# A change to a kernel

A Trainium2 kernel in Tile for eight cores. Each change is traced through the code before it is run; then its result is given, and at the end why.

## The reference

~~~python
import numpy as np
import jax
import jax.numpy as jnp
def _softmax(x, axis=-1):
    return jax.nn.softmax(x, axis=axis)
def _gelu(x):
    return jax.nn.gelu(x, approximate=True)
def _silu(x):
    return jax.nn.silu(x)
def _sigmoid(x):
    return jax.nn.sigmoid(x)
def _layernorm(x, axis=-1, eps=1e-05):
    m = jnp.mean(x, axis=axis, keepdims=True)
    v = jnp.var(x, axis=axis, keepdims=True)
    return (x - m) / jnp.sqrt(v + eps)
def _scatter_add(tgt, idx, src, axis=0):
    return tgt.at[idx].add(src)
def _segment_sum(src, seg, n):
    return jax.ops.segment_sum(src, seg, n)
kernel_name = 'mk_flamingo_gated_d1_seqx_r4_c52141'
def setup_float32(seed: int=0):
    np.random.seed(seed)
    _w = jnp.asarray
    def _rec_inputs():
        import jax
        import jax.numpy as jnp
        _rk = jax.random.key(0)
        x = 7.22e-05 + 1 * jax.random.normal(jax.random.fold_in(_rk, 1), (8, 256, 512), jnp.float32)
        _lenS = 256 - jax.random.randint(jax.random.fold_in(_rk, 7), (8,), 0, max(1, 256 // 4) + 1, jnp.int32)
        _lenS2 = 256 - jax.random.randint(jax.random.fold_in(_rk, 8), (8,), 0, max(1, 256 // 4) + 1, jnp.int32)
        _ctx_512P = jax.random.normal(jax.random.fold_in(_rk, 11), (8, 16, 128), jnp.float32)
        _ctx_512c = jax.random.dirichlet(jax.random.fold_in(_rk, 511), 0.3 * jnp.ones((16,), jnp.float32), (8, 256))
        _ctx_512t = jnp.einsum('bsk,bkd->bsd', _ctx_512c, _ctx_512P)
        _ctx_512t = _ctx_512t * jax.lax.rsqrt(jnp.mean(jnp.square(_ctx_512t)) + 1e-12) * 0.953939
        ctx_512 = -0.000514642 + 1.00011 * (_ctx_512t + 0.3 * jax.random.normal(jax.random.fold_in(_rk, 611), (8, 256, 128), jnp.float32))
        _g = jax.random.normal(jax.random.fold_in(_rk, 9001), (2, 1), jnp.float32)
        _g = jnp.sign(_g) * jnp.maximum(jnp.abs(_g), 1.0) + (_g == 0) * 1.0
        g_xattn = _g[0]
        g_ffn = _g[1]
        return (x, ctx_512, g_xattn, g_ffn)
    x, ctx_512, g_xattn, g_ffn = _rec_inputs()
    def _L0_xattn_setup():
        import jax, jax.numpy as jnp
        import numpy as np
        import math
        NUM_Q_HEADS = 32
        NUM_KV_HEADS = 8
        key = jax.random.key(0)
        k1, k2, k3 = jax.random.split(key, 3)
        B, S, E = (2, 512, 512)
        kv_E = NUM_KV_HEADS * (E // NUM_Q_HEADS)
        q = jax.random.normal(k1, (B, S, E), dtype=jnp.float32)
        k = jax.random.normal(k2, (B, S, kv_E), dtype=jnp.float32)
        v = jax.random.normal(k3, (B, S, kv_E), dtype=jnp.float32)
        return {'q': q, 'k': k, 'v': v}
    _L0_xattn_all = _L0_xattn_setup()
    _L0_xattn_in = {k: v for k, v in _L0_xattn_all.items() if k in ()}
    del _L0_xattn_all
    def _L0_ffn_setup():
        import jax, jax.numpy as jnp
        import numpy as np
        HIDDEN = 512
        INTER = 1408
        B, S = (2, 512)
        def _ternary(key, shape):
            return jax.random.randint(key, shape, -1, 2).astype(jnp.float32)
        key = jax.random.key(0)
        ks = jax.random.split(key, 7)
        x = jax.random.normal(ks[0], (B, S, HIDDEN), dtype=jnp.float32)
        gate_w = _ternary(ks[1], (INTER, HIDDEN))
        up_w = _ternary(ks[2], (INTER, HIDDEN))
        down_w = _ternary(ks[3], (HIDDEN, INTER))
        gate_s = jax.random.uniform(ks[4], (INTER,), minval=0.01, maxval=0.1, dtype=jnp.float32)
        up_s = jax.random.uniform(ks[5], (INTER,), minval=0.01, maxval=0.1, dtype=jnp.float32)
        down_s = jax.random.uniform(ks[6], (HIDDEN,), minval=0.01, maxval=0.1, dtype=jnp.float32)
        return {'x': x, 'gate_w': gate_w, 'up_w': up_w, 'down_w': down_w, 'gate_s': gate_s, 'up_s': up_s, 'down_s': down_s}
    _L0_ffn_all = _L0_ffn_setup()
    _L0_ffn_in = {k: v for k, v in _L0_ffn_all.items() if k in ('gate_w', 'up_w', 'down_w', 'gate_s', 'up_s', 'down_s')}
    del _L0_ffn_all
    return {'x': x, 'ctx_512': ctx_512, 'g_xattn': g_xattn, 'g_ffn': g_ffn, 'L0_ffn_gate_w': _L0_ffn_in['gate_w'], 'L0_ffn_up_w': _L0_ffn_in['up_w'], 'L0_ffn_down_w': _L0_ffn_in['down_w'], 'L0_ffn_gate_s': _L0_ffn_in['gate_s'], 'L0_ffn_up_s': _L0_ffn_in['up_s'], 'L0_ffn_down_s': _L0_ffn_in['down_s']}
def reference_float32(x, ctx_512, g_xattn, g_ffn, L0_ffn_gate_w, L0_ffn_up_w, L0_ffn_down_w, L0_ffn_gate_s, L0_ffn_up_s, L0_ffn_down_s):
    import jax
    import jax.numpy as jnp
    def _L0_xattn_ref(q, k, v):
        import jax, jax.numpy as jnp
        import numpy as np
        import math
        NUM_Q_HEADS = 32
        NUM_KV_HEADS = 8
        B, S, E = q.shape
        H, KV = (NUM_Q_HEADS, NUM_KV_HEADS)
        D = E // H
        G = H // KV
        scale = math.sqrt(D)
        qh = q.reshape(B, S, KV, G, D).transpose(0, 2, 3, 1, 4)
        kh = k.reshape(B, S, KV, D).transpose(0, 2, 1, 3)
        vh = v.reshape(B, S, KV, D).transpose(0, 2, 1, 3)
        scores = jnp.einsum('bkgsd,bktd->bkgst', qh, kh) / scale
        weights = jax.nn.softmax(scores, axis=-1)
        out = jnp.einsum('bkgst,bktd->bkgsd', weights, vh)
        return out.transpose(0, 3, 1, 2, 4).reshape(B, S, E)
    def _L0_ffn_ref(x, gate_w, up_w, down_w, gate_s, up_s, down_s):
        import jax, jax.numpy as jnp
        import numpy as np
        HIDDEN = 512
        INTER = 1408
        B, S = (2, 512)
        def _ternary(key, shape):
            return jax.random.randint(key, shape, -1, 2).astype(jnp.float32)
        b, s, h = x.shape
        xf = x.reshape(b * s, h)
        g = jnp.einsum('th,ih->ti', xf, gate_w) * gate_s
        u = jnp.einsum('th,ih->ti', xf, up_w) * up_s
        hdn = jax.nn.silu(g) * u
        out = jnp.einsum('ti,hi->th', hdn, down_w) * down_s
        return out.reshape(b, s, -1)
    x = x + jnp.tanh(g_xattn[0]) * _L0_xattn_ref(_layernorm(x, axis=-1), ctx_512, ctx_512)
    x = x + jnp.tanh(g_ffn[0]) * _L0_ffn_ref(_layernorm(x, axis=-1), L0_ffn_gate_w, L0_ffn_up_w, L0_ffn_down_w, L0_ffn_gate_s, L0_ffn_up_s, L0_ffn_down_s)
    return x
_drawn_inputs = setup_float32
def setup_float32(seed=0):
    import zlib
    import numpy as np
    out = dict(_drawn_inputs(seed))
    spreads = {}
    factors = {}
    for name, (base, spread) in spreads.items():
        noise = np.random.default_rng([zlib.crc32(name.encode()), seed]).standard_normal(out[name].shape)
        drawn = base * np.exp(spread * noise) if base else spread * noise
        out[name] = jnp.asarray(drawn.astype(out[name].dtype))
    for name, factor in factors.items():
        out[name] = (out[name] * factor).astype(out[name].dtype)
    return out
def setup_inputs():
    return {k: jnp.asarray(v).astype(jnp.bfloat16) for k, v in setup_float32(0).items()}
def reference(**inputs):
    out = reference_float32(**{k: v.astype(jnp.float32) for k, v in inputs.items()})
    return jax.tree.map(lambda v: v.astype(jnp.bfloat16), out)
~~~

## The kernel

This version passes the check below.

~~~python
import concourse.bass as bass
from concourse import mybir
from concourse.libnrt import (
    PhysicalAddress,
    get_dma_mask_from_physical,
    logical_to_physical_core_id,
)
F32 = mybir.dt.float32
BF16 = mybir.dt.bfloat16
ALU = mybir.AluOpType
AF = mybir.ActivationFunctionType
ENG = mybir.EngineType
BRANCH = (ENG.PE, ENG.Activation, ENG.DVE, ENG.Pool, ENG.SP)
N_CORES = 8
GROUPS = [list(range(N_CORES))]
EPS = 1e-5
NT = 11
K_NORM2 = 170.0
def input_shard_spec():
    cores = ("core_a", "core_b", "hbm")
    return {
        "x": (cores, None, None),
        "ctx_512": (cores, None, None),
    }
def kernel(tc, ins, outs):
    nc = tc.nc
    x, ctx = ins["x"], ins["ctx_512"]
    gw, uw, dw = ins["L0_ffn_gate_w"], ins["L0_ffn_up_w"], ins["L0_ffn_down_w"]
    gs, us, ds = ins["L0_ffn_gate_s"], ins["L0_ffn_up_s"], ins["L0_ffn_down_s"]
    out = outs[0]
    with (
        tc.tile_pool(name="one", bufs=1) as one,
        tc.tile_pool(name="work", bufs=2) as work,
        tc.tile_pool(name="small", bufs=4) as small,
        tc.tile_pool(name="pp", bufs=3) as pp,
        tc.tile_pool(name="psc", bufs=2, space=bass.MemoryType.PSUM) as psc,
        tc.tile_pool(name="pgu", bufs=2, space=bass.MemoryType.PSUM) as pgu,
        tc.tile_pool(name="pm", bufs=2, space=bass.MemoryType.PSUM) as pm,
    ):
        x_sb = one.tile([128, 2, 512], BF16, name="x_sb")
        ctx_sb = one.tile([128, 2, 8, 16], BF16, name="ctx_sb")
        s_rows = one.tile([2 * NT, 128], BF16, name="s_rows")
        s_col = one.tile([128, 2 * NT], F32, name="s_col")
        h_col = one.tile([128, NT], F32, name="h_col")
        c_col = one.tile([128, NT], F32, name="c_col")
        ds_row = one.tile([128, 512], BF16, name="ds_row")
        ds_tg = one.tile([128, 512], BF16, name="ds_tg")
        g_t = one.tile([128, 4, NT * 128], BF16, name="g_t")
        u_t = one.tile([128, 4, NT * 128], BF16, name="u_t")
        d_t = one.tile([128, NT, 512], BF16, name="d_t")
        d_s = one.tile([128, NT, 512], BF16, name="d_s")
        g_in = one.tile([128, 2], BF16, name="g_in")
        tg_x = one.tile([128, 1], F32, name="tg_x")
        sq = one.tile([128, 16, 16], F32, name="sq")
        norm2 = one.tile([128, 16], F32, name="norm2")
        too_long = one.tile([128, 16], BF16, name="too_long")
        flag = one.tile([1, 1], mybir.dt.int32, name="flag")
        tg = one.tile([128, 2], F32, name="tg")
        ones = one.tile([128, 128], BF16, name="ones")
        ident = one.tile([128, 128], BF16, name="ident")
        neg_half = one.tile([128, 1], F32, name="neg_half")
        v_aug = one.tile([128, 2, 8, 17], BF16, name="v_aug")
        knat = one.tile([128, 2, 4 * 144], BF16, name="knat")
        km = one.tile([128, 4, 2, 128], BF16, name="km")
        recv = [
            one.tile([128, 8, n], BF16, name=f"recv{i}") for i, n in enumerate((512, 256, 256))
        ]
        class LayerNorm:
            def __init__(self, name, chunks):
                self.name, self.chunks = name, chunks
                self.st = small.tile([128, chunks, 6], F32, name=f"st_{name}", tag="st")
            def stats(self, i, src):
                nc.vector.bn_stats(self.st[:, i], src)
            def aggregate(self):
                self.mv = small.tile([128, 2], F32, name=f"mv_{self.name}", tag="mv")
                self.ve = small.tile([128, 1], F32, name=f"ve_{self.name}", tag="ve")
                nc.vector.bn_aggr(self.mv[:], self.st[:])
                nc.vector.tensor_scalar(self.ve[:], self.mv[:, 1:2], EPS, None, ALU.add)
            def rstd(self):
                self.rs = small.tile([128, 1], F32, name=f"rs_{self.name}", tag="rs")
                nc.gpsimd.tensor_tensor(self.rs[:], self.ve[:], neg_half[:], ALU.pow)
            def apply(self, dst, src):
                nc.vector.tensor_scalar(
                    dst, src, self.mv[:, 0:1], self.rs[:, 0:1], ALU.subtract, ALU.mult
                )
        kps, qt = {}, {}
        def bank(shape, dtype, name):
            whole = pm.tile([128, 512 if dtype == F32 else 1024], dtype, name=name, tag="m")
            n = 1
            for d in shape[1:]:
                n *= d
            flat = whole[0 : shape[0], 0:n]
            if len(shape) == 2:
                return flat
            dims = "abc"[: len(shape) - 1]
            sizes = {d: e for d, e in zip(dims[1:], shape[2:])}
            return flat.rearrange(f"p ({' '.join(dims)}) -> p {' '.join(dims)}", **sizes)
        def keys_transposed(half):
            kps[half] = bank([128, 2, 2, 128], BF16, f"kps{half}")
            for j in range(2):
                for t in range(2):
                    lo = 128 * (2 * half + j)
                    nc.tensor.transpose(kps[half][:, j, t], knat[:, t, lo : lo + 128], ident[:])
        spare, sc_of, p_of, pv_of, x1_of, ln_of = {}, {}, {}, {}, {}, {}
        def unit(i):
            return i // 8, (i % 8) // 2, i % 2
        def scores(i):
            s, j, t = unit(i)
            sc_of[i] = psc.tile([128, 2, 4, 128], F32, name=f"sc{i}", tag="sc")
            for h in range(2):
                rows = slice(64 * h, 64 * (h + 1))
                nc.tensor.matmul(
                    sc_of[i][:, h], lhsT=km[rows, j, t], rhs=qt[s][rows], start=True, stop=True
                )
        def exponent(i):
            p_of[i] = pp.tile([128, 2, 4, 128], BF16, name=f"p{i}", tag="p")
            nc.scalar.activation(p_of[i][:], sc_of[i][:], AF.Exp, scale=0.25)
        def values(i):
            s, j, t = unit(i)
            if t == 0:
                both = bank([128, 512], F32, f"pv{s}{j}")
                pv_of[s, j] = both[:, 0:136].rearrange("p (n e) -> p n e", e=17)
                spare[s, j] = both[:, 256:512].rearrange("p (n e) -> p n e", e=128)
            for h in range(2):
                for g in range(4):
                    nc.tensor.matmul(
                        pv_of[s, j][:, 4 * h + g], lhsT=p_of[i][:, h, g],
                        rhs=v_aug[:, t, j + 4 * h], start=t == 0 and h == 0 and g == 0,
                        stop=t == 1, skip_group_check=True,
                    )
        def pair(t, j):
            return t.rearrange("p (h j e) -> p h j e", h=2, j=4)[:, :, j]
        def finalize(s, j):
            pv = pv_of[s, j]
            if j == 0:
                x1_of[s] = one.tile([128, 512], F32, name=f"x1_{s}")
                ln_of[s] = LayerNorm(f"f{s}", 8)
            rec = small.tile([128, 8, 1], F32, name=f"rec{s}{j}", tag="rec")
            nc.vector.reciprocal(rec[:], pv[:, :, 16:17])
            at = work.tile([128, 8, 16], F32, name=f"at{s}{j}", tag="at")
            nc.vector.tensor_tensor(
                at[:], pv[:, :, 0:16], rec[:].to_broadcast([128, 8, 16]), ALU.mult
            )
            nc.vector.scalar_tensor_tensor(
                pair(x1_of[s][:], j), at[:].rearrange("p (h g) d -> p h (g d)", h=2), tg_x[:],
                pair(x_sb[:, s], j), ALU.mult, ALU.add,
            )
            pair_stats(s, j)
        def pair_stats(s, j):
            for h in range(2):
                ln_of[s].stats(2 * j + h, pair(x1_of[s][:], j)[:, h])
        def subtract_max():
            q_half = one.tile([128, 2, 2, 4, 128], BF16, name="q_half")
            nc.vector.memset(q_half[:], 0.0)
            for s in range(2):
                for h in range(2):
                    rows = slice(64 * h, 64 * (h + 1))
                    nc.vector.tensor_copy(q_half[rows, s, h], qt[s][rows])
            pv = pv_of[1, 0][:, 0:2]
            with tc.For_i(0, 4, name="pairs") as j:
                for s, h, g0 in [(s, h, g0) for s in range(2) for h in range(2) for g0 in (0, 2)]:
                    sn = pgu.tile([128, 2, 256], F32, name=f"sn{s}{h}{g0}", tag="gu")
                    for n in range(2):
                        nc.tensor.matmul(
                            sn[:, n], lhsT=q_half[:, s, h, g0 + n],
                            rhs=km[:, bass.ds(j, 1)].rearrange("p c t k -> p (c t k)"),
                            start=True, stop=True,
                        )
                    top = small.tile([128, 2], F32, name=f"top{s}{h}{g0}", tag="top")
                    nc.vector.tensor_reduce(
                        out=top[:], in_=sn[:], axis=mybir.AxisListType.X, op=ALU.max
                    )
                    bias = small.tile([128, 2], F32, name=f"bias{s}{h}{g0}", tag="bias")
                    nc.vector.tensor_scalar(bias[:], top[:], -0.25, None, ALU.mult)
                    pn = work.tile([128, 2, 256], BF16, name=f"pn{s}{h}{g0}", tag="pn")
                    for n in range(2):
                        nc.scalar.activation(
                            pn[:, n], sn[:, n], AF.Exp, bias=bias[:, n : n + 1], scale=0.25
                        )
                    pt_ps = pgu.tile([128, 2, 2, 128], BF16, name=f"pt_ps{s}{h}{g0}", tag="gu")
                    for n in range(2):
                        for t in range(2):
                            nc.tensor.transpose(
                                pt_ps[:, n, t], pn[:, n, 128 * t : 128 * (t + 1)], ident[:]
                            )
                    pt = work.tile([128, 2, 2, 128], BF16, name=f"pt{s}{h}{g0}", tag="pt")
                    nc.vector.tensor_copy(pt[:], pt_ps[:])
                    for n in range(2):
                        for t in range(2):
                            nc.tensor.matmul(
                                pv[:, n], lhsT=pt[:, n, t],
                                rhs=v_aug[:, t, bass.ds(j + 4 * h, 1)].rearrange("p c e -> p (c e)"),
                                start=t == 0, stop=t == 1,
                            )
                    rec = small.tile([128, 2, 1], F32, name=f"recx{s}{h}{g0}", tag="recx")
                    nc.vector.reciprocal(rec[:], pv[:, :, 16:17])
                    at = work.tile([128, 2, 16], F32, name=f"atx{s}{h}{g0}", tag="atx")
                    nc.vector.tensor_tensor(
                        at[:], pv[:, :, 0:16], rec[:].to_broadcast([128, 2, 16]), ALU.mult
                    )
                    cols = x_sb[:, s, bass.ds(64 * j + (256 * h + 16 * g0), 32)]
                    nc.vector.scalar_tensor_tensor(
                        cols, at[:].rearrange("p h d -> p (h d)"), tg[:, 0:1], cols,
                        ALU.mult, ALU.add,
                    )
            for i in (11, 12):
                nc.scalar.activation(
                    sc_of[i][:].rearrange("p h g q -> p (h g q)"),
                    x_sb[:].rearrange("p s e -> p (s e)"), AF.Copy, scale=0.0,
                )
            nc.vector.memset(qt[1][:], 0.0)
            nc.vector.memset(tg_x[:], 0.0)
            nc.vector.memset(pv_of[1, 0], 1.0)
            nc.vector.memset(pv_of[1, 1], 1.0)
            for j in range(4):
                nc.vector.tensor_copy(pair(x1_of[0][:], j), pair(x_sb[:, 0], j))
                pair_stats(0, j)
        zq = {}
        def queries_apply(s):
            zq[s] = work.tile([128, 4, 8, 16], BF16, name=f"zq{s}", tag="zq")
            src = x_sb[:, s].rearrange("p (c g d) -> p c g d", c=8, g=4)
            dst = zq[s][:].rearrange("p g c d -> p c g d")
            for g in (slice(0, 2), slice(2, 4)) if s == 0 else (slice(0, 4),):
                lns[s].apply(dst[:, :, g], src[:, :, g])
        def queries_transpose(s):
            qt[s] = one.tile([128, 4, 128], BF16, name=f"qt{s}")
            n = 2 if s == 0 else 4
            for g0 in range(0, 4, n):
                ps = pgu.tile([128, n, 128], BF16, name=f"qps{s}{g0}", tag="gu")
                for g in range(n):
                    nc.tensor.transpose(
                        ps[:, g], zq[s][:, g0 + g].rearrange("p c d -> p (c d)"), ident[:]
                    )
                nc.vector.tensor_copy(qt[s][:, g0 : g0 + n], ps[:])
        with tc.manual_schedule():
            nc.sync.dma_start(out=x_sb[:, 0], in_=x[0, 0:128, :])
            nc.scalar.dma_start(
                out=ctx_sb[:], in_=ctx[0].rearrange("(t p) (k d) -> p t k d", p=128, d=16)
            )
            nc.vector.memset(ones[:], 1.0)
            nc.vector.memset(neg_half[:], -0.5)
            nc.sync.dma_start(out=x_sb[:, 1], in_=x[0, 128:256, :])
            warm = small.tile([128, 1], F32, name="warm", tag="warm")
            nc.scalar.activation(warm[:], neg_half[:], AF.Exp)
            for i in range(3):
                lo, hi = 512 * i, min(512 * (i + 1), NT * 128)
                k0, k1 = 4 * i, min(4 * (i + 1), NT)
                nc.sync.dma_start_transpose(
                    out=d_t[:, k0:k1], in_=dw[:, 128 * k0 : 128 * k1]
                )
                for src, dst in ((gw, g_t), (uw, u_t)):
                    nc.sync.dma_start_transpose(out=dst[:, :, lo:hi], in_=src[lo:hi, :])
            nc.gpsimd.affine_select(
                out=ident[:], in_=ones[:], pattern=[[-1, 128]], compare_op=ALU.is_equal,
                fill=0.0, base=0, channel_multiplier=1,
            )
            for i, name in enumerate(("g_xattn", "g_ffn")):
                nc.gpsimd.dma_start(
                    out=g_in[:, i : i + 1],
                    in_=ins[name][:].unsqueeze(0).to_broadcast([128, 1]),
                )
            nc.gpsimd.dma_start(out=ds_row[:], in_=ds[:].unsqueeze(0).to_broadcast([128, 512]))
            for w, src in enumerate((gs, us)):
                nc.gpsimd.dma_start(
                    out=s_rows[NT * w : NT * (w + 1), :],
                    in_=src.rearrange("(k p) -> k p", p=128),
                )
            nc.vector.memset(knat[:], 0.0)
            nc.vector.memset(v_aug[:, :, :, 16:17], 1.0)
            heat = psc.tile([128, 4, 128], F32, name="heat", tag="sc")
            def warm_up(n, to, start):
                nc.tensor.matmul(
                    to, lhsT=ones[:], rhs=ones[:].unsqueeze(1).to_broadcast([128, n, 128]),
                    start=start, stop=True, skip_group_check=not start,
                )
            for i in range(7):
                warm_up(4, heat[:], True)
            lns = [LayerNorm(f"q{s}", 1) for s in range(2)]
            lns[0].stats(0, x_sb[:, 0])
            for h in range(2):
                nc.vector.tensor_copy(
                    knat[:].rearrange("p t (j e) -> p t j e", e=144)[:, :, :, 64 * h : 64 * h + 16],
                    ctx_sb[:, :, 4 * h : 4 * h + 4],
                )
            lns[0].aggregate()
            lns[0].rstd()
            nc.gpsimd.tensor_copy(v_aug[:, :, :, 0:16], ctx_sb[:])
            for half in range(2):
                keys_transposed(half)
                nc.scalar.copy(km[:, 2 * half : 2 * half + 2], kps[half])
            warm_up(2, heat[:, 0:2], True)
            queries_apply(0)
            queries_transpose(0)
            scores(0)
            exponent(0)
            scores(1)
            nc.scalar.activation(tg[:], g_in[:], AF.Tanh)
            nc.gpsimd.tensor_copy(tg_x[:], tg[:, 0:1])
            nc.gpsimd.tensor_tensor(
                sq[:], ctx_sb[:].rearrange("p t k d -> p (t k) d"),
                ctx_sb[:].rearrange("p t k d -> p (t k) d"), ALU.mult,
            )
            lns[1].stats(0, x_sb[:, 1])
            lns[1].aggregate()
            lns[1].rstd()
            queries_apply(1)
            nc.gpsimd.tensor_scalar(ds_tg[:], ds_row[:], tg[:, 1:2], None, ALU.mult)
            def scale_down(k0, k1):
                for k in range(k0, k1):
                    nc.gpsimd.tensor_tensor(d_s[:, k], d_t[:, k], ds_tg[:], ALU.mult)
            scale_down(0, 5)
            nc.vector.tensor_reduce(
                out=norm2[:], in_=sq[:], axis=mybir.AxisListType.X, op=ALU.add
            )
            nc.vector.tensor_scalar(too_long[:], norm2[:], K_NORM2, None, ALU.is_gt)
            for i in range(8):
                if i:
                    exponent(i)
                scores(i + 2)
                values(i)
                warm_up(2, spare[unit(i)[:2]], False)
                if i % 2:
                    finalize(*unit(i)[:2])
                if i == 2:
                    queries_transpose(1)
                if i == 3:
                    s_ps = pgu.tile([128, 2 * NT], BF16, name="s_ps", tag="gu")
                    nc.tensor.transpose(s_ps[:], s_rows[:], ident[0 : 2 * NT, 0 : 2 * NT])
                    nc.vector.tensor_copy(s_col[:], s_ps[:])
                    nc.vector.tensor_scalar(h_col[:], s_col[:, 0:NT], 0.5, None, ALU.mult)
                    nc.vector.tensor_tensor(c_col[:], h_col[:], s_col[:, NT:], ALU.mult)
                if i == 3:
                    fl_ps = pgu.tile([1, 16], F32, name="fl_ps", tag="gu")
                    nc.tensor.matmul(
                        fl_ps[:], lhsT=ones[:, 0:1], rhs=too_long[:], start=True, stop=True
                    )
                    nc.vector.tensor_reduce(
                        out=flag[:], in_=fl_ps[:], axis=mybir.AxisListType.X, op=ALU.max
                    )
            def gate_up(w, k, b):
                return (g_t, u_t)[w][:, b, 128 * k : 128 * (k + 1)]
            groups = [(s, k, min(k + 2, NT)) for s in range(2) for k in range(0, NT, 2)]
            gu_of, zt_of, zf_of = {}, {}, {}
            hdn = [one.tile([128, NT, 128], BF16, name=f"hdn{s}") for s in range(2)]
            pieces = []
            halves = [slice(256 * n, 256 * (n + 1)) for n in range(2)]
            def normalize(s):
                zf_of[s] = work.tile([128, 512], BF16, name=f"zf{s}", tag="z")
                for cols in halves:
                    ln_of[s].apply(zf_of[s][:, cols], x1_of[s][:, cols])
            def transpose_z(s):
                if s not in zt_of:
                    zt_of[s] = one.tile([128, 4, 128], BF16, name=f"zt{s}")
                for n in range(2):
                    if s == 0:
                        ps = pgu.tile([128, 2, 128], BF16, name=f"zps{s}{n}", tag="gu")
                    else:
                        ps = bank([128, 2, 128], BF16, f"zps{s}{n}")
                    for b in range(2):
                        lo = 128 * (2 * n + b)
                        nc.tensor.transpose(ps[:, b], zf_of[s][:, lo : lo + 128], ident[:])
                    nc.vector.tensor_copy(zt_of[s][:, 2 * n : 2 * n + 2], ps[:])
            def multiply(n, only=None, redo=False):
                s, k0, k1 = groups[n]
                pool, tag = ((pgu, "gu"), (psc, "sc"))[n in (3, 4, 7, 8, 11)]
                if only in (None, 0) and not redo:
                    gu_of[n] = pool.tile([128, 2, 2, 128], F32, name=f"gu{n}", tag=tag)
                for k in range(k0, k1) if only is None else (k0 + only,):
                    for w in range(2):
                        for b in range(4):
                            nc.tensor.matmul(
                                gu_of[n][:, w, k - k0], lhsT=gate_up(w, k, b),
                                rhs=zt_of[s][:, b], start=b == 0, stop=b == 3,
                            )
            def gate(n):
                s, k0, k1 = groups[n]
                if s:
                    si = small.tile([128, 2, 128], F32, name=f"si{n}", tag="th")
                    for k in range(k0, k1):
                        nc.scalar.activation(
                            si[:, k - k0], gu_of[n][:, 0, k - k0], AF.Silu,
                            scale=s_col[:, k : k + 1],
                        )
                    for k in range(k0, k1):
                        nc.vector.scalar_tensor_tensor(
                            hdn[s][:, k], si[:, k - k0], s_col[:, NT + k : NT + k + 1],
                            gu_of[n][:, 1, k - k0], ALU.mult, ALU.mult,
                        )
                    return
                th = small.tile([128, 2, 128], F32, name=f"th{n}", tag="th")
                for k in range(k0, k1):
                    nc.scalar.activation(
                        th[:, k - k0], gu_of[n][:, 0, k - k0], AF.Tanh, scale=h_col[:, k : k + 1]
                    )
                w = k1 - k0
                nc.vector.scalar_tensor_tensor(
                    th[:, 0:w], th[:, 0:w], 1.0, gu_of[n][:, 0, 0:w], ALU.add, ALU.mult
                )
                for k in range(k0, k1):
                    nc.vector.scalar_tensor_tensor(
                        hdn[s][:, k], th[:, k - k0], c_col[:, k : k + 1],
                        gu_of[n][:, 1, k - k0], ALU.mult, ALU.mult,
                    )
            def project(s, lo, hi):
                yo = bank([128, hi - lo], F32, f"yo{s}{lo}")
                for k in range(NT):
                    nc.tensor.matmul(
                        yo, lhsT=hdn[s][:, k], rhs=d_s[:, k, lo:hi],
                        start=k == 0, stop=k == NT - 1,
                    )
                o = one.tile([128, hi - lo], BF16, name=f"o{s}{lo}")
                nc.vector.tensor_tensor(o[:], yo, x1_of[s][:, lo:hi], ALU.add)
                pieces.append((s, lo, hi, o))
            ln_of[0].aggregate()
            ln_of[0].rstd()
            scale_down(5, 10)
            normalize(0)
            for i in range(8, 16):
                exponent(i)
                if i in (13, 15):
                    gate((i - 13) // 2)
                if i + 2 < 16:
                    scores(i + 2)
                if i == 9:
                    unsafe = nc.values_load(flag[:], engines=BRANCH, min_val=0, max_val=128)
                values(i)
                if i < 11:
                    warm_up(2, spare[unit(i)[:2]], False)
                if i == 10:
                    transpose_z(0)
                    with tc.If(unsafe > 0, name="long_keys"):
                        subtract_max()
                        ln_of[0].aggregate()
                        ln_of[0].rstd()
                        normalize(0)
                        transpose_z(0)
                    finalize(1, 0)
                if i >= 11:
                    multiply((i - 11) // 2, (i - 11) % 2)
                    if i % 2:
                        finalize(*unit(i)[:2])
            multiply(2, 1)
            ln_of[1].aggregate()
            ln_of[1].rstd()
            scale_down(10, NT)
            multiply(3)
            gate(2)
            multiply(4)
            normalize(1)
            gate(3)
            multiply(5)
            transpose_z(1)
            gate(4)
            gate(5)
            multiply(6)
            project(0, 0, 512)
            for n in range(6, 12):
                if n + 1 < 12:
                    multiply(n + 1)
                gate(n)
            project(1, 0, 256)
            project(1, 256, 512)
            with tc.collective(
                replica_groups=GROUPS, shared_outs=[r[:] for r in recv], sems=6
            ) as cc:
                for arm in tc.SwitchCoreId([ENG.Pool, ENG.SP, ENG.Activation], n=256):
                    r = arm.logical % N_CORES
                    base = arm.logical - r
                    par = arm.node_id_4
                    me = arm.pa.phys
                    def phys(q):
                        return logical_to_physical_core_id(base + q, par, trn_type="TRN2")
                    ph0 = phys(0)
                    pa0 = PhysicalAddress.from_phys(ph0, node_id=par)
                    groups = ((1, 4), (4, 8))
                    if r == 0:
                        cc.wait_entry_barrier(synchronizes=[t[:] for t in recv])
                    for i, (s, lo, hi, o) in enumerate(pieces):
                        if r:
                            cc.remote_dma(
                                recv[i][:, r], o[:], remote_sem=cc.sems[2 * i + (r >= 4)],
                                pid=pa0.pnc, routing_id=pa0.rid,
                                dma_engine_mask=get_dma_mask_from_physical(me, ph0),
                            )
                            continue
                        dst = out[:, 128 * s : 128 * (s + 1), lo:hi].rearrange("r p e -> p r e")
                        nc.sync.dma_start(out=dst[:, 0], in_=o[:])
                        for j, (r0, r1) in enumerate(groups):
                            total = sum(
                                get_dma_mask_from_physical(phys(q), ph0).bit_count()
                                for q in range(r0, r1)
                            )
                            cc.wait_inc(cc.sems[2 * i + j], total, acquire=[recv[i][:, r0:r1]])
                            queue = nc.scalar if i and j else nc.sync
                            queue.dma_start(out=dst[:, r0:r1], in_=recv[i][:, r0:r1])
~~~

## The check

Each version is built for the chip and then run in the instruction-level simulator with its race detector on. The run must end, and the outputs must be finite and agree with the reference within bounds. A version can fail by a data race, a semaphore race, a deadlock, NaN or inf, wrong values, a read of memory that it has not written, or a refusal by the build. The simulator fills memory that was never written with NaN and refuses most reads of bytes that still belong to an earlier tile. Tile gives a tile its slot at its first write; tiles of one tag take their slots in the order in which the code first writes them, while other ready work may be reordered; a deadlock over slots is found when the kernel is built.

## Change 1, to the kernel above

~~~diff
--- before.py
+++ after.py
@@ -115,12 +115,15 @@
         def exponent(i):
             p_of[i] = pp.tile([128, 2, 4, 128], BF16, name=f"p{i}", tag="p")
             nc.scalar.activation(p_of[i][:], sc_of[i][:], AF.Exp, scale=0.25)
+        def new_pair(s, j):
+            if (s, j) not in pv_of:
+                both = bank([128, 512], F32, f"pv{s}{j}")
+                pv_of[s, j] = both[:, 0:136].rearrange("p (n e) -> p n e", e=17)
+                spare[s, j] = both[:, 136:512].rearrange("p (n e) -> p n e", e=94)
         def values(i):
             s, j, t = unit(i)
             if t == 0:
-                both = bank([128, 512], F32, f"pv{s}{j}")
-                pv_of[s, j] = both[:, 0:136].rearrange("p (n e) -> p n e", e=17)
-                spare[s, j] = both[:, 256:512].rearrange("p (n e) -> p n e", e=128)
+                new_pair(s, j)
             for h in range(2):
                 for g in range(4):
                     nc.tensor.matmul(
@@ -267,14 +270,14 @@
                 )
             nc.vector.memset(knat[:], 0.0)
             nc.vector.memset(v_aug[:, :, :, 16:17], 1.0)
-            heat = psc.tile([128, 4, 128], F32, name="heat", tag="sc")
-            def warm_up(n, to, start):
+            heat = psc.tile([128, 4, 94], F32, name="heat", tag="sc")
+            def warm_up(to, start=False):
                 nc.tensor.matmul(
-                    to, lhsT=ones[:], rhs=ones[:].unsqueeze(1).to_broadcast([128, n, 128]),
+                    to, lhsT=ones[:], rhs=ones[:, 0:94].unsqueeze(1).to_broadcast([128, 4, 94]),
                     start=start, stop=True, skip_group_check=not start,
                 )
-            for i in range(7):
-                warm_up(4, heat[:], True)
+            for i in range(9):
+                warm_up(heat[:], start=True)
             lns = [LayerNorm(f"q{s}", 1) for s in range(2)]
             lns[0].stats(0, x_sb[:, 0])
             for h in range(2):
@@ -288,12 +291,15 @@
             for half in range(2):
                 keys_transposed(half)
                 nc.scalar.copy(km[:, 2 * half : 2 * half + 2], kps[half])
-            warm_up(2, heat[:, 0:2], True)
+            warm_up(heat[:], start=True)
             queries_apply(0)
             queries_transpose(0)
             scores(0)
             exponent(0)
             scores(1)
+            new_pair(0, 0)
+            for i in range(5):
+                warm_up(spare[0, 0], start=True)
             nc.scalar.activation(tg[:], g_in[:], AF.Tanh)
             nc.gpsimd.tensor_copy(tg_x[:], tg[:, 0:1])
             nc.gpsimd.tensor_tensor(
@@ -318,7 +324,7 @@
                     exponent(i)
                 scores(i + 2)
                 values(i)
-                warm_up(2, spare[unit(i)[:2]], False)
+                warm_up(spare[unit(i)[:2]])
                 if i % 2:
                     finalize(*unit(i)[:2])
                 if i == 2:
@@ -417,28 +423,28 @@
             normalize(0)
             for i in range(8, 16):
                 exponent(i)
-                if i in (13, 15):
-                    gate((i - 13) // 2)
+                if i == 14:
+                    gate(0)
                 if i + 2 < 16:
                     scores(i + 2)
                 if i == 9:
                     unsafe = nc.values_load(flag[:], engines=BRANCH, min_val=0, max_val=128)
                 values(i)
                 if i < 11:
-                    warm_up(2, spare[unit(i)[:2]], False)
+                    warm_up(spare[unit(i)[:2]])
                 if i == 10:
-                    transpose_z(0)
                     with tc.If(unsafe > 0, name="long_keys"):
                         subtract_max()
                         ln_of[0].aggregate()
                         ln_of[0].rstd()
                         normalize(0)
-                        transpose_z(0)
+                    transpose_z(0)
                     finalize(1, 0)
                 if i >= 11:
                     multiply((i - 11) // 2, (i - 11) % 2)
                     if i % 2:
                         finalize(*unit(i)[:2])
+            gate(1)
             multiply(2, 1)
             ln_of[1].aggregate()
             ln_of[1].rstd()
~~~

### Trace

1. The hunks in order.
 - `new_pair(s, j)` allocates the `pm` tag "m" bank. `pv_of` covers columns 0:136 and `spare` covers 136:512, shaped [128, 4, 94].
 - `heat` becomes [128, 4, 94] F32 in `psc` tag "sc". `warm_up` streams 4 x 94 columns, and nine calls replace seven.
 - The single later call on `heat` takes the new shape.
 - After `scores(1)`, `new_pair(0, 0)` and five `warm_up(spare[0, 0], start=True)` are added.
 - The calls in both unit loops use the new signature.
 - `gate(0)` moves from i == 13 to i == 14, and `gate(1)` moves from i == 15 to after the loop.
 - The two `transpose_z(0)` calls, one before the `tc.If` and one inside it, become one call after it.

2. Shapes. 512 - 136 = 376 = 4 x 94, so the rearrange is exact. 376 fp32 is 1504 bytes, inside one 2 KiB bank and under 512 output columns. The moving operand is bf16 `ones[:, 0:94]` broadcast to [128, 4, 94], which matches `to`. `ones` is memset before the first warm-up. The slot size of tag "sc" is set by the `sc` tiles at 4096 bytes, so PSUM stays at 4 + 2 + 2 = 8 banks.

3. Can a warm-up with `start=True` destroy attention sums? The five added calls run before `values(0)`. They clear the written-bits of the bank of pv00, then set those of columns 136:512. In `values(0)`, t = 0, h = 0, g = 0 has `start=True` and clears the whole bank again, as the Trainium skill's PSUM page describes for the zero region. The matmuls for g = 1 and later find clear bits and overwrite, and unit 1 (t = 1) accumulates. After each of units 0 to 10, `warm_up(spare[...])` has `start=False`. It touches only 136:512, disjoint from 0:136, so pv is unharmed. The spare sums are finite multiples of 128 and nobody reads them.

4. Does the earlier allocation upset tag "m"? Its order of first writes is kps0, kps1, pv00, pv01, pv02 and so on. pv00 needs the slot of kps0, which the `nc.scalar.copy(km[...], kps[half])` of half 0 frees. That copy is issued before the new calls and depends on none of them. At i == 0, `new_pair(0, 0)` finds the key and makes no second tile. For (0, 1) at i == 2 the key is absent and a bank is taken. pv02 at i == 4 follows `finalize(0, 0)` at i == 1, so there is no cycle.

5. Tag "sc": heat, sc0 and sc1 use two slots. sc1 needs the slot of heat, whose last access is the warm-up before `queries_apply(0)`. That is free in time.

6. The moved gates. With i = 11 and 12, `multiply(0, 0)` and `multiply(0, 1)` fill gu0. With i = 13 and 14 gu1 is filled, and at i = 15 `multiply(2, 0)` first writes gu2. Tag "gu" has two slots, so gu2 needs gu0 released. `gate(0)` now stands at i == 14, after both halves of gu0 and before gu2 is written. `gate(1)` after the loop follows both halves of gu1. The next "gu" tile after gu2 is gu5 (3 and 4 are in `psc`), later than `gate(1)` and `gate(2)`. gu3 in "sc" needs an old score tile, read by `exponent(14)` or an earlier one. This order does not deadlock.

7. The move of `transpose_z(0)`. Which tile does it read? Its transposes read `zf_of[s][:, lo : lo + 128]`, so the dictionary entry at trace time decides. The first `normalize(0)`, before the loop, executes `zf_of[s] = work.tile([128, 512], BF16, name=f"zf{s}", tag="z")` and writes that tile, here called A. Inside `with tc.If(unsafe > 0, ...)`, `normalize(0)` executes the same line again. The Python body is always traced, whatever the runtime flag, so `zf_of[0]` becomes a second tile, B. The only instructions that write B are the two `ln_of[0].apply(...)` of that body.

8. In the version before, the outer `transpose_z(0)` stood before the If and read A. The inner one read B and wrote the same `zt_of[0]`, guarded by `if s not in zt_of`. Either path therefore left `zt_of[0]` valid. Now the only call stands after the block and reads B on both paths. A has no reader left.

9. Which path runs? `too_long` is set where the squared norm of a 16-element key slice exceeds `K_NORM2 = 170.0`. `ctx_512` has an rms near 1, so the typical squared norm is about 16. The scaled mixture can stretch an extreme slice towards the threshold, yet every one of the eight cores would have to exceed it for B to be written everywhere. At least one core, most likely all, gets flag 0 and skips the body.

10. On a skipping core, B is unwritten. Tag "z" has `bufs=2`. If B takes the other slot, nothing has written it before (`zf1` comes later, at `normalize(1)`), so the bytes are the simulator's NaN fill. If B takes the slot of A because A was released after its last write, the bytes hold data of an earlier tile. Both are reads of contents that B does not own. No semaphore wait repairs this, because the producer is not executed.

11. Does anything else written in the If leak the same way? `ln_of[0].mv`, `ve` and `rs` are also rebound there, but once they are rebound `ln_of[0].apply` is called only by that inner `normalize(0)` and never after the block. `finalize(1, 0)` after the If reads pv10, written by `values(8)` and `values(9)`, and `tg_x`, written earlier. `zt_of[0]` is first written after the If, unconditionally, before `multiply(0, 0)` at i == 11. Only B leaks.

12. Weighing. The warm-up changes, bank layout and moved gates close by the lines in steps 2 to 6. The fault of steps 7 to 10 does not depend on timing. The first transpose of `transpose_z(0)` on a core with short keys should read a tile that only the skipped branch writes. NaN in `zt_of[0]`, then in the outputs, would be the consequence, but the unwritten read is met first. The forecast is a failure by a read of memory never written.

Verdict before the run: it reads memory that it has not written, or goes out of bounds (chance of passing: 4 in 100).

### Result

The version produced NaN or inf.

~~~text
concourse.bass_interp.WorkerFailure: Worker process crashed during simulation: 1 (exit code 1), 2 (exit code 1), 3 (exit code 1), 4 (exit code 1), 5 (exit code 1), 6 (exit code 1), 7 (exit code 1), 8 (exit code 1)
Worker 1 raised bass_rust.NonfiniteError: zps00_737 has 32768 nan elements, 100%
(The other workers' errors are in this exception's `raised`, and on stderr.)
~~~

## Trying a fix

Steps 7 to 10 found it: `zps00_737` is the first output of `transpose_z(0)`, and 32768 = 128 x 2 x 128 is all of it, fed by tile B. The repair must keep both `normalize(0)` calls on tile A, leaving the single transpose after the block.

~~~diff
--- before.py
+++ after.py
@@ -352,5 +352,6 @@
             halves = [slice(256 * n, 256 * (n + 1)) for n in range(2)]
             def normalize(s):
-                zf_of[s] = work.tile([128, 512], BF16, name=f"zf{s}", tag="z")
+                if s not in zf_of:
+                    zf_of[s] = work.tile([128, 512], BF16, name=f"zf{s}", tag="z")
                 for cols in halves:
                     ln_of[s].apply(zf_of[s][:, cols], x1_of[s][:, cols])
~~~

The first `normalize(0)` fills A on every core, and the branch overwrites A only where it runs, so the transpose reads written data on both paths. Tag "z" now holds only `zf0` and `zf1` in two slots. The rebound `mv` and `rs` stay inside the branch. What remains is the risk that the NaN hid a fault in the wider `spare` region or the moved gates, whose slot orders and written-bits close on reading. Chance of passing: 92 in 100.

The patched version passed the check.

The pass bears out that on a core that skips the branch the single `transpose_z(0)` must read the tile written before it. It does not show the rewrite in the branch at work: no output printed here shows a core that took the branch, so that path rests on the code. The patched version was not run on a chip. The patch cures the fault and gives up no hunk of the change. The run did not test the new warm-ups or the moved gates alone. Restoring the transposes before and inside the block would also mend it, but would take back that part of the change.

## Why change 1 failed

The rule, from the code: a tile whose only writes stand in a branch that may be skipped holds nothing valid after it on the path that skips it. Python traces the body of the `tc.If` whatever the flag, so a name rebound there stays rebound on both paths.

Before the change, each `transpose_z(0)` stood on the same side of the branch's start as the `normalize(0)` whose tile it read, one before the block and one inside it, so no read of B crossed the end of the branch.

On a chip this is harm too, not run: the transposes would take stale SBUF bytes in place of the normalized rows, giving wrong outputs.

The trace in hindsight. The forecast was right about the cause; steps 7, 8 and 10 decided it. Step 12 is false in "but the unwritten read is met first": the message is a NonfiniteError on the transposes' output, and no unwritten read was refused. The result settles the doubt in step 10 between its two cases: all NaN means never-written bytes, not data of the first tile. It also fits step 9, since all eight workers crashed, though only worker 1's error is printed. The bank, tag and gate counts of steps 2 to 6 recount correctly, and the patched version keeps those lines. Step 11 found no other leak, and the patched version's pass agrees.

To carry over. When a read moves from both before and inside a conditional block to after it, check which tile its Python name is bound to once the body is traced, and whether the skipped path writes that tile.
